# A change to a kernel

A Trainium2 kernel in Tile for eight cores. Each change is traced through the code before it is run; then its result is given, and at the end why.

## The inputs

From the reference program:

~~~python
kernel_name = 'mk_conv_preact_d1_conv_nchw256_54c41c'
~~~

The reference program's inputs, by name, type and shape, before any split over the cores:

~~~text
x: bfloat16 [64, 256, 28, 28]
L0_conv_M: bfloat16 [256, 256, 3, 3]
L0_conv_Z: bfloat16 [8, 256, 256, 3, 3]
L0_conv_alpha: bfloat16 [256, 1, 1]
L0_conv_rv: bfloat16 [1, 8]
~~~

## The kernel

This version passes the check below.

~~~python
import numpy as np
from concourse import mybir
from concourse.libnrt import PhysicalAddress, logical_to_physical_core_id
from concourse.replica_groups import get_dma_mask_from_physical
CORES = ("core_a", "core_b", "hbm")
BF = mybir.dt.bfloat16
F32 = mybir.dt.float32
ALU = mybir.AluOpType
ACT = mybir.ActivationFunctionType
AX = mybir.AxisListType
GROUPS = [list(range(8))]
SLOTS = 6
ROUNDS = 20
NI = 8
HW = 784
T = 14
W = 28
ORDER = (0, 3, 1, 2)
def input_shard_spec():
    return {
        "x": (CORES, None, None, None),
        "L0_conv_M": (CORES, None, None, None),
        "L0_conv_Z": (None, CORES, None, None, None),
    }
def _tables():
    p = np.arange(128)
    c = np.zeros((128, 224), np.float32)
    c[:, :128] = np.where(p[:, None] // 8 == p[None, :] // 8, -1.0, 0.0)
    for b in range(3):
        for j in range(32):
            c[32 * b + j, 128 + 32 * b + j] = 1.0
    return c
def kernel(tc, ins, outs):
    nc = tc.nc
    x, M, Z = ins["x"], ins["L0_conv_M"], ins["L0_conv_Z"]
    alpha, rv = ins["L0_conv_alpha"], ins["L0_conv_rv"]
    out = outs[0]
    tab_d = nc.inline_tensor(_tables(), name="tables")
    from contextlib import ExitStack
    with ExitStack() as st:
        const = st.enter_context(tc.sbuf_pool(name="const", bufs=1))
        upool = st.enter_context(tc.sbuf_pool(name="u", bufs=3))
        rpool = st.enter_context(tc.sbuf_pool(name="r", bufs=2))
        tmp = st.enter_context(tc.sbuf_pool(name="tmp", bufs=2))
        opool = st.enter_context(tc.sbuf_pool(name="o", bufs=3))
        psum = st.enter_context(tc.psum_pool(name="ps", bufs=2))
        zt = [const.tile([96, 3, 1152], BF, name=f"zt{ic}") for ic in range(2)]
        xt = [const.tile([128, 2, HW], BF, name=f"x{i}") for i in range(NI)]
        tab = const.tile([128, 224], F32, name="tab")
        neg = const.tile([128, 128], BF, name="neg")
        rvb = const.tile([96, 8], BF, name="rvb")
        rvx = const.tile([96, 9], F32, name="rvx")
        pk = const.tile([96, 2, 32], F32, name="pk")
        rsel = const.tile([96, 3, 32], BF, name="rsel")
        al_b = const.tile([128, 2], BF, name="al_b")
        al = const.tile([128, 2], F32, name="al")
        zero = const.tile([128, 512], BF, name="zero")
        sg0 = const.tile([128, 1], BF, name="sg0")
        g1 = const.tile([128, 32, 6], BF, name="g1")
        gsum = const.tile([128, 32, 6], BF, name="gsum")
        wmine = [const.tile([128, 32, 6], BF, name=f"wm{q}") for q in range(4)]
        wall = [const.tile([128, 256, 6], BF, name=f"wall{q}") for q in range(4)]
        slots = [const.tile([128, 7, HW], BF, name=f"slot{k}") for k in range(SLOTS)]
        zf = Z.rearrange("k o i a b -> (k o) (i a b)")
        mf = M.rearrange("o i a b -> o (i a b)")
        def load_x(eng, i):
            eng.dma_start(xt[i][:], x[i].rearrange("(h p) a b -> p h (a b)", p=128))
        st.enter_context(tc.manual_schedule())
        nc.vector.memset(zero[:], 0.0)
        nc.sync.dma_start(tab[:], tab_d[:])
        nc.scalar.dma_start(rvb[:], rv[0:1, :].to_broadcast([96, 8]))
        for ic in range(2):
            cols = slice(ic * 1152, ic * 1152 + 1152)
            nc.sync.dma_start(zt[ic][0:32, 0, :], mf[:, cols])
            nc.sync.dma_start(zt[ic][32:96, 0, :], zf[0:64, cols])
            nc.sync.dma_start(zt[ic][:, 1:3, :], zf[64:256, cols].rearrange("(g p) f -> p g f", p=96))
        load_x(nc.sync, 0)
        load_x(nc.sync, 1)
        with nc.allow_non_contiguous_dma(reason="two values per partition"):
            nc.gpsimd.dma_start(al_b[:], alpha.rearrange("(h p) a b -> p (h a b)", p=128))
        cc = st.enter_context(tc.collective(
            replica_groups=GROUPS, shared_outs=[w[:] for w in wall] + [s[:] for s in slots],
            sems=4 + 2 * ROUNDS - SLOTS))
        nc.scalar.activation(sg0[:], zero[:, 0:1], ACT.Sign)
        warm = psum.tile([128, 512], F32, name="warm", tag="B0")
        for k in range(9):
            nc.tensor.matmul(warm[:], zero[:, 0:128], zero[:], start=True, stop=True)
        nc.vector.memset(rvx[:, 0:1], 1.0)
        nc.vector.tensor_copy(rvx[:, 1:9], rvb[:])
        for g in range(3):
            v = 3 * g
            blk = lambda b: tab[0:96, 128 + 32 * b:160 + 32 * b]
            nc.vector.tensor_scalar(pk[:, 0], blk(0), rvx[:, v:v + 1], None, op0=ALU.mult)
            nc.vector.scalar_tensor_tensor(pk[:, 1], blk(1), rvx[:, v + 1:v + 2], pk[:, 0],
                                           op0=ALU.mult, op1=ALU.add)
            nc.vector.scalar_tensor_tensor(rsel[:, g, :], blk(2), rvx[:, v + 2:v + 3], pk[:, 1],
                                           op0=ALU.mult, op1=ALU.add)
        nc.vector.tensor_copy(neg[:], tab[:, 0:128])
        wps = psum.tile([128, 2, 512], F32, name="wps", tag="A")
        for ic in range(2):
            for tap in range(9):
                for g in range(3):
                    nc.tensor.matmul(
                        wps[:, ic, tap * 32:tap * 32 + 32],
                        zt[ic][:, g, tap::9],
                        rsel[:, g, :],
                        start=(g == 0), stop=(g == 2),
                    )
            for ky, dst in ((0, wmine[0]), (2, wmine[3]), (1, g1)):
                nc.scalar.activation(
                    dst[:, :, 3 * ic:3 * ic + 3].rearrange("p j k -> p k j"),
                    wps[:, ic, 96 * ky:96 * ky + 96].rearrange("p (k j) -> p k j", j=32), ACT.Sign)
        def gather(q):
            inc = cc.remote_dma_broadcast_einops(
                wall[q][:].rearrange("p (r j) c -> p r (j c)", r=8),
                wmine[q][:].rearrange("p j c -> p (j c)"),
                remote_sem=cc.sems[q], repeat="R p f -> S p R f")
            cc.wait_inc(cc.sems[q], inc, acquire=[wall[q][:]])
        gather(0)
        gather(3)
        nc.vector.tensor_tensor(gsum[:], wmine[0][:], wmine[3][:], op=ALU.add)
        nc.vector.tensor_tensor(gsum[:], gsum[:], g1[:], op=ALU.add)
        nc.vector.tensor_scalar(wmine[1][:], gsum[:], 0.5, None, op0=ALU.mult)
        gather(1)
        nc.vector.tensor_tensor(wmine[2][:], wmine[1][:], g1[:], op=ALU.subtract)
        gather(2)
        nc.vector.tensor_copy(al[:], al_b[:])
        def sums_on_pe(i):
            mps = psum.tile([128, 2, 112], F32, name="mps", tag="B1")
            for ic in range(2):
                for c in range(7):
                    nc.tensor.matmul(mps[:, ic, :], neg[:], xt[i][:, ic, c * 112:c * 112 + 112],
                                     start=(c == 0), stop=(c == 6))
            return mps
        def reduced(mps):
            nsum = tmp.tile([128, 2], F32, name="nsum")
            nc.vector.tensor_reduce(nsum[:], mps[:], axis=AX.X, op=ALU.add)
            return nsum
        def sums_on_act(i):
            part = tmp.tile([128, 2], F32, name="part")
            junk = rpool.tile([128, HW], BF, name="junk", tag="junk")
            for ic in range(2):
                nc.scalar.activation(junk[:], xt[i][:, ic, :], ACT.Copy, accum_out=part[:, ic:ic + 1])
            return part
        def signs(i, nsum):
            r = rpool.tile([128, 2, HW], BF, name="r")
            for ic in range(2):
                nc.scalar.activation(r[:, ic, :], xt[i][:, ic, :], ACT.Sign,
                                     bias=nsum[:, ic:ic + 1], scale=float(8 * HW))
            return r
        def transform(r, parts, u=None):
            u = u or upool.tile([128, 2, 4, T, W], BF, name="u")
            rr = r[:].rearrange("p c (t e w) -> p c t e w", t=T, e=2)
            for c in parts:
                ev, od = rr[:, c, :, 0, :], rr[:, c, :, 1, :]
                nc.vector.tensor_tensor(u[:, c, 0, 1:T], od[:, :, 0:T - 1], od[:, :, 1:T], op=ALU.subtract)
                nc.vector.tensor_scalar(u[:, c, 0, 0], od[:, :, 0], -1.0, None, op0=ALU.mult)
                nc.vector.tensor_tensor(u[:, c, 3, 0:T - 1], ev[:, :, 1:T], ev[:, :, 0:T - 1], op=ALU.subtract)
                nc.vector.tensor_scalar(u[:, c, 3, T - 1], ev[:, :, T - 1], -1.0, None, op0=ALU.mult)
                nc.vector.tensor_tensor(u[:, c, 1], od, ev, op=ALU.add)
                nc.vector.tensor_tensor(u[:, c, 2], od, ev, op=ALU.subtract)
            return u
        spans = {1: (slice(0, W), slice(0, W)), 0: (slice(1, W), slice(0, W - 1)),
                 2: (slice(0, W - 1), slice(1, W))}
        def conv(i, oh, u, part=None, t0=0, t1=T):
            m = t1 - t0
            pa = psum.tile([128, 2, 512], F32, name="pa", tag="A")
            pb = [psum.tile([128, T, W], F32, name=f"pb{k}", tag=f"B{k}") for k in range(2)]
            dst = {
                1: pa[:, 0, 0:m * W].rearrange("p (t w) -> p t w", t=m),
                2: pa[:, 1, 0:m * W].rearrange("p (t w) -> p t w", t=m),
                0: pb[0][:, 0:m], 3: pb[1][:, 0:m],
            }
            nsum = None
            order = ORDER if i == 0 else (1, 2, 0, 3)
            for pos in order:
                if part is not None and pos == order[-1]:
                    nc.tensor.matmul(pa[:, 1, 400:402], tab[:, 0:128], part[:], start=True, stop=True)
                n = 0
                for ic in range(2):
                    for kx in (1, 0, 2):
                        so, si = spans[kx]
                        nc.tensor.matmul(
                            dst[pos][:, :, so],
                            wall[pos][:, 128 * oh:128 * oh + 128, ic * 3 + kx],
                            u[:, ic, pos, t0:t1, si],
                            start=(n == 0), stop=(n == 5),
                        )
                        n += 1
            return pa, pb
        def nsum_of(pa):
            nsum = tmp.tile([128, 2], F32, name="nsum")
            nc.vector.tensor_copy(nsum[:], pa[:, 1, 400:402])
            return nsum
        def output(i, oh, pa, pb, t0=0, t1=T):
            m = t1 - t0
            f = m * W
            ot = opool.tile([128, HW], BF, name="ot")
            c12 = tmp.tile([128, 2, 392], F32, name="c12")
            nc.scalar.activation(c12[:, :, 0:f], pa[:, :, 0:f], ACT.Copy, scale=al[:, oh:oh + 1])
            sd = tmp.tile([128, 2, 392], F32, name="sd")
            nc.vector.tensor_tensor(sd[:, 0, 0:f], c12[:, 0, 0:f], c12[:, 1, 0:f], op=ALU.add)
            nc.vector.tensor_tensor(sd[:, 1, 0:f], c12[:, 0, 0:f], c12[:, 1, 0:f], op=ALU.subtract)
            t2 = tmp.tile([128, 2, T, W], F32, name="t2")
            xr = xt[i][:, oh, :].rearrange("p (t e w) -> p t e w", t=T, e=2)
            for k in range(2):
                nc.vector.scalar_tensor_tensor(
                    t2[:, k, 0:m], pb[k][:, 0:m], al[:, oh:oh + 1], xr[:, t0:t1, k, :],
                    op0=ALU.mult, op1=ALU.add)
            nc.vector.tensor_tensor(
                ot[:, 0:2 * f].rearrange("p (t e w) -> p e t w", t=m, e=2),
                t2[:, :, 0:m], sd[:, :, 0:f].rearrange("p e (t w) -> p e t w", t=m), op=ALU.add)
            return ot
        o5 = out.rearrange("(r i) (h p) a b -> i h p r (a b)", r=8, p=128)
        credits, rounds = [], []
        def deliver(i, oh, ot, t0=0, t1=T):
            n = len(rounds)
            rounds.append(None)
            slot = slots[n % SLOTS]
            px = slice(2 * W * t0, 2 * W * t1)
            f = 2 * W * (t1 - t0)
            if n >= SLOTS:
                cc.wait_inc(cc.sems[4 + ROUNDS + n - SLOTS], credits[n - SLOTS], block_collective=True)
            for arm in tc.SwitchCoreId([mybir.EngineType.Pool, mybir.EngineType.SP], n=256):
                rank = arm.logical % 8
                root = arm.logical - rank
                def phys(r):
                    return logical_to_physical_core_id(root + r, arm.node_id_4, trn_type="TRN2")
                mask = [get_dma_mask_from_physical(phys(r), phys(0)) for r in range(8)]
                if rank:
                    dpa = PhysicalAddress.from_phys(phys(0), node_id=arm.node_id_4)
                    cc.remote_dma(slot[:, rank - 1, 0:f], ot[:, 0:f], remote_sem=cc.sems[4 + n],
                                  pid=dpa.pnc, routing_id=dpa.rid, dma_engine_mask=mask[rank])
                else:
                    nc.sync.dma_start(o5[i, oh, :, 0, px], ot[:, 0:f])
                    cc.wait_inc(cc.sems[4 + n], sum(bin(m).count("1") for m in mask[1:]), acquire=[slot[:, :, 0:f]])
                    nc.sync.dma_start(o5[i, oh, :, 1:8, px], slot[:, :, 0:f])
            if n + SLOTS < ROUNDS:
                credit = cc.remote_sem_update_broadcast(cc.sems[4 + ROUNDS + n], release=[slot[:]])
                credits.append(credit.ins.remote_sem_inc())
        both, each = [slice(0, 2)], [slice(0, 1), slice(1, 2)]
        quarters = [(0, 0, 7), (0, 7, T), (1, 0, 7), (1, 7, T)]
        halves = [(0, 0, T), (1, 0, T)]
        m0, m1 = sums_on_pe(0), sums_on_pe(1)
        r0 = signs(0, reduced(m0))
        load_x(nc.scalar, 2)
        us = {0: transform(r0, each[:1])}
        r1 = signs(1, reduced(m1))
        load_x(nc.scalar, 3)
        load_x(nc.scalar, 4)
        transform(r0, each[1:], us[0])
        steps = [(i, k) for i in range(NI) for k in (quarters if i in (0, NI - 1) else halves)]
        part = nsum = None
        acc = {}
        def start(s, part=None):
            i, (oh, t0, t1) = steps[s]
            acc[s] = conv(i, oh, us[i], part, t0, t1)
        def finish(s):
            i, (oh, t0, t1) = steps[s]
            deliver(i, oh, output(i, oh, *acc.pop(s), t0, t1), t0, t1)
        start(0)
        for s, (i, k) in enumerate(steps):
            nxt = s + 1 < len(steps)
            if i == 0 and s == 1:
                part = sums_on_act(2)
                load_x(nc.scalar, 5)
            if nxt and steps[s + 1][0] == i:
                start(s + 1, part if i == 0 and s == 1 else None)
            first = s == 0 or steps[s - 1][0] != i
            if first and 0 < i < NI - 2:
                nsum = nsum_of(acc[s][0])
            if s == 2:
                r2 = signs(2, nsum_of(acc[s][0]))
            finish(s)
            if i == 0:
                if s == 0:
                    us[1] = transform(r1, both)
                if s == 3:
                    us[2] = transform(r2, both)
            elif first and i < NI - 2:
                us[i + 2] = transform(signs(i + 2, nsum), both)
            if nxt and steps[s + 1][0] != i:
                part = sums_on_act(i + 3) if i + 3 < NI else None
                if i == 0:
                    load_x(nc.scalar, 6)
                if i == 1:
                    load_x(nc.scalar, 7)
                start(s + 1, part)
~~~

## The check

Each version is built for the chip and then run in the instruction-level simulator with its race detector on. The run must end, and the outputs must be finite and agree with the reference within bounds. A version can fail by a data race, a semaphore race, a deadlock, NaN or inf, wrong values, a read of memory that it has not written, or a refusal by the build. The simulator fills memory that was never written with NaN and refuses most reads of bytes that still belong to an earlier tile. Tile gives a tile its slot at its first write; tiles of one tag take their slots in the order in which the code first writes them, while other ready work may be reordered; a deadlock over slots is found when the kernel is built. The race detector takes semaphore waits and drains, with what follows from them, as order. Queue order serves between TensorE's matmuls and transposes, except in the row-tile case below; on another engine it does not order a compute instruction's write after an earlier compute instruction's read, whatever the distance. It also counts as data races, when nothing orders them, two engines on one PSUM bank and 32-partition quadrant, reads included; two matmuls from different row tiles of one tiling mode into one bank and quadrant; and two Pool instructions in which different Q7 cores both read or both write the same 16 partitions, the cores being counted from each operand's start partition. A wait on an engine's compute instruction covers its earlier compute instructions. Most reads of SBUF or PSUM bytes last written under another tensor's name are refused, padding included.

## Change 1, to the kernel above

~~~diff
--- before.py
+++ after.py
@@ -5,6 +5,7 @@
 CORES = ("core_a", "core_b", "hbm")
 BF = mybir.dt.bfloat16
 F32 = mybir.dt.float32
+F16 = mybir.dt.float16
 ALU = mybir.AluOpType
 ACT = mybir.ActivationFunctionType
 AX = mybir.AxisListType
@@ -148,18 +149,20 @@
                 nc.scalar.activation(r[:, ic, :], xt[i][:, ic, :], ACT.Sign,
                                      bias=nsum[:, ic:ic + 1], scale=float(8 * HW))
             return r
-        def transform(r, parts, u=None):
-            u = u or upool.tile([128, 2, 4, T, W], BF, name="u")
+        def new_u():
+            return upool.tile([128, 2, 4, T, W], BF, name="u")
+        def transform(r, u, c, which=(0, 3, 1, 2)):
             rr = r[:].rearrange("p c (t e w) -> p c t e w", t=T, e=2)
-            for c in parts:
-                ev, od = rr[:, c, :, 0, :], rr[:, c, :, 1, :]
-                nc.vector.tensor_tensor(u[:, c, 0, 1:T], od[:, :, 0:T - 1], od[:, :, 1:T], op=ALU.subtract)
-                nc.vector.tensor_scalar(u[:, c, 0, 0], od[:, :, 0], -1.0, None, op0=ALU.mult)
-                nc.vector.tensor_tensor(u[:, c, 3, 0:T - 1], ev[:, :, 1:T], ev[:, :, 0:T - 1], op=ALU.subtract)
-                nc.vector.tensor_scalar(u[:, c, 3, T - 1], ev[:, :, T - 1], -1.0, None, op0=ALU.mult)
-                nc.vector.tensor_tensor(u[:, c, 1], od, ev, op=ALU.add)
-                nc.vector.tensor_tensor(u[:, c, 2], od, ev, op=ALU.subtract)
-            return u
+            ev, od = rr[:, c, :, 0, :], rr[:, c, :, 1, :]
+            for pos in which:
+                if pos == 0:
+                    nc.vector.tensor_tensor(u[:, c, 0, 1:T], od[:, :, 0:T - 1], od[:, :, 1:T], op=ALU.subtract)
+                    nc.vector.tensor_scalar(u[:, c, 0, 0], od[:, :, 0], -1.0, None, op0=ALU.mult)
+                elif pos == 3:
+                    nc.vector.tensor_tensor(u[:, c, 3, 0:T - 1], ev[:, :, 1:T], ev[:, :, 0:T - 1], op=ALU.subtract)
+                    nc.vector.tensor_scalar(u[:, c, 3, T - 1], ev[:, :, T - 1], -1.0, None, op0=ALU.mult)
+                else:
+                    nc.vector.tensor_tensor(u[:, c, pos], od, ev, op=ALU.add if pos == 1 else ALU.subtract)
         spans = {1: (slice(0, W), slice(0, W)), 0: (slice(1, W), slice(0, W - 1)),
                  2: (slice(0, W - 1), slice(1, W))}
         def conv(i, oh, u, part=None, t0=0, t1=T):
@@ -196,20 +199,19 @@
             m = t1 - t0
             f = m * W
             ot = opool.tile([128, HW], BF, name="ot")
-            c12 = tmp.tile([128, 2, 392], F32, name="c12")
-            nc.scalar.activation(c12[:, :, 0:f], pa[:, :, 0:f], ACT.Copy, scale=al[:, oh:oh + 1])
-            sd = tmp.tile([128, 2, 392], F32, name="sd")
+            c12 = tmp.tile([128, 2, 392], F16, name="c12")
+            nc.scalar.copy(c12[:, :, 0:f], pa[:, :, 0:f])
+            sd = tmp.tile([128, 2, 392], F16, name="sd")
             nc.vector.tensor_tensor(sd[:, 0, 0:f], c12[:, 0, 0:f], c12[:, 1, 0:f], op=ALU.add)
             nc.vector.tensor_tensor(sd[:, 1, 0:f], c12[:, 0, 0:f], c12[:, 1, 0:f], op=ALU.subtract)
             t2 = tmp.tile([128, 2, T, W], F32, name="t2")
-            xr = xt[i][:, oh, :].rearrange("p (t e w) -> p t e w", t=T, e=2)
             for k in range(2):
-                nc.vector.scalar_tensor_tensor(
-                    t2[:, k, 0:m], pb[k][:, 0:m], al[:, oh:oh + 1], xr[:, t0:t1, k, :],
-                    op0=ALU.mult, op1=ALU.add)
-            nc.vector.tensor_tensor(
-                ot[:, 0:2 * f].rearrange("p (t e w) -> p e t w", t=m, e=2),
-                t2[:, :, 0:m], sd[:, :, 0:f].rearrange("p e (t w) -> p e t w", t=m), op=ALU.add)
+                nc.vector.tensor_tensor(
+                    t2[:, k, 0:m], pb[k][:, 0:m], sd[:, k, 0:f].rearrange("p (t w) -> p t w", t=m), op=ALU.add)
+            nc.vector.scalar_tensor_tensor(
+                ot[:, 0:2 * f].rearrange("p (t e w) -> p e t w", t=m, e=2), t2[:, :, 0:m], al[:, oh:oh + 1],
+                xt[i][:, oh, :].rearrange("p (t e w) -> p e t w", t=T, e=2)[:, :, t0:t1],
+                op0=ALU.mult, op1=ALU.add)
             return ot
         o5 = out.rearrange("(r i) (h p) a b -> i h p r (a b)", r=8, p=128)
         credits, rounds = [], []
@@ -238,51 +240,53 @@
             if n + SLOTS < ROUNDS:
                 credit = cc.remote_sem_update_broadcast(cc.sems[4 + ROUNDS + n], release=[slot[:]])
                 credits.append(credit.ins.remote_sem_inc())
-        both, each = [slice(0, 2)], [slice(0, 1), slice(1, 2)]
+        both, c0, c1 = slice(0, 2), slice(0, 1), slice(1, 2)
         quarters = [(0, 0, 7), (0, 7, T), (1, 0, 7), (1, 7, T)]
         halves = [(0, 0, T), (1, 0, T)]
-        m0, m1 = sums_on_pe(0), sums_on_pe(1)
-        r0 = signs(0, reduced(m0))
-        load_x(nc.scalar, 2)
-        us = {0: transform(r0, each[:1])}
-        r1 = signs(1, reduced(m1))
-        load_x(nc.scalar, 3)
-        load_x(nc.scalar, 4)
-        transform(r0, each[1:], us[0])
         steps = [(i, k) for i in range(NI) for k in (quarters if i in (0, NI - 1) else halves)]
-        part = nsum = None
-        acc = {}
-        def start(s, part=None):
+        acc, rs, us, parts = {}, {}, {}, {}
+        def start(s):
             i, (oh, t0, t1) = steps[s]
-            acc[s] = conv(i, oh, us[i], part, t0, t1)
+            acc[s] = conv(i, oh, us[i], parts.get(s), t0, t1)
         def finish(s):
             i, (oh, t0, t1) = steps[s]
             deliver(i, oh, output(i, oh, *acc.pop(s), t0, t1), t0, t1)
+        plan = {2: (1, 2, 3, 4), 3: (3, 4, 5, 6)}
+        for j in range(4, NI):
+            plan[j] = tuple(2 * j - 3 + k for k in range(4))
+        m0, m1 = sums_on_pe(0), sums_on_pe(1)
+        rs[0] = signs(0, reduced(m0))
+        load_x(nc.scalar, 2)
+        us[0] = new_u()
+        transform(rs[0], us[0], c0, (0,))
+        transform(rs[0], us[0], c1, (0,))
+        transform(rs[0], us[0], both, (3,))
+        rs[1] = signs(1, reduced(m1))
+        load_x(nc.scalar, 3)
+        load_x(nc.scalar, 4)
+        transform(rs[0], us[0], both, (1, 2))
         start(0)
-        for s, (i, k) in enumerate(steps):
-            nxt = s + 1 < len(steps)
-            if i == 0 and s == 1:
-                part = sums_on_act(2)
-                load_x(nc.scalar, 5)
-            if nxt and steps[s + 1][0] == i:
-                start(s + 1, part if i == 0 and s == 1 else None)
-            first = s == 0 or steps[s - 1][0] != i
-            if first and 0 < i < NI - 2:
-                nsum = nsum_of(acc[s][0])
-            if s == 2:
-                r2 = signs(2, nsum_of(acc[s][0]))
-            finish(s)
-            if i == 0:
-                if s == 0:
-                    us[1] = transform(r1, both)
-                if s == 3:
-                    us[2] = transform(r2, both)
-            elif first and i < NI - 2:
-                us[i + 2] = transform(signs(i + 2, nsum), both)
-            if nxt and steps[s + 1][0] != i:
-                part = sums_on_act(i + 3) if i + 3 < NI else None
-                if i == 0:
-                    load_x(nc.scalar, 6)
-                if i == 1:
-                    load_x(nc.scalar, 7)
-                start(s + 1, part)
+        for s in range(len(steps)):
+            for j, p in plan.items():
+                if p[0] == s:
+                    parts[p[1]] = sums_on_act(j)
+                    if j + 3 < NI:
+                        load_x(nc.scalar, j + 3)
+            if s + 1 < len(steps):
+                start(s + 1)
+            for j, p in plan.items():
+                if p[1] == s:
+                    nsum = nsum_of(acc[s][0])
+                    finish(s)
+                    rs[j] = signs(j, nsum)
+            if s in acc:
+                finish(s)
+            if s == 0:
+                us[1] = new_u()
+                transform(rs[1], us[1], both)
+            for j, p in plan.items():
+                if p[2] == s:
+                    us[j] = new_u()
+                    transform(rs[j], us[j], c0)
+                if p[3] == s:
+                    transform(rs[j], us[j], c1)
~~~

### Trace

1. The diff, hunk by hunk.
 - `F16` is a new dtype name.
 - `new_u()` takes the `u` tile out of `transform`. `transform(r, u, c, which)` now writes a chosen set of positions for one channel slice.
 - `output`: `c12` and `sd` become fp16, and `nc.scalar.copy` replaces the scaled activation. `t2` becomes `pb[k] + sd[k]`, and one `scalar_tensor_tensor` writes `ot` from `t2`, `al` and `xt`.
 - The driver: a `plan` table of four step numbers per image, with dicts `rs`, `us`, `parts`; `start` reads `parts.get(s)`. `deliver`, `conv` and the pools are unchanged.

2. Step numbering. Image 0 has four quarters, s = 0..3. Images 1 to 6 have two halves each, s = 4..15. Image 7 has s = 16..19. That is 20 steps, equal to `ROUNDS`. The plan gives 2:(1,2,3,4), 3:(3,4,5,6), 4:(5,6,7,8), 5:(7,8,9,10), 6:(9,10,11,12), 7:(11,12,13,14).

3. Is each `finish` called once, in order? At s = 2, `p[1] == s` for j = 2, so `finish(2)` pops `acc[2]`; then `if s in acc` is false. At s = 3 no `p[1]` matches (those are 2, 4, 6, 8, 10, 12), so the later `finish` runs. At s = 19 there is no `start(20)`, and the later `finish` runs again. Rounds therefore run 0..19 as before, with the same slots and credits: n = 6 waits on `credits[0]`, n = 19 on `credits[13]`, and 14 credits exist because `n + 6 < 20`. The collective order stays intact.

4. Is `parts` present when `conv` needs it? At s = 1, `parts[2] = sums_on_act(2)` comes before `start(2)`. At s = 3 `parts[4]` comes before `start(4)`; at s = 11 `parts[12]` before `start(12)`. Each key is written one line group before its reader. `nsum_of(acc[s][0])` runs only at those keys, so `pa[:, 1, 400:402]` is always written by the `part` matmul of that same `pa`.

5. Could that matmul damage another group in the bank? For s = 2 the order is `ORDER`, whose last entry is 2, so the `part` matmul precedes position 2's own `start=True` group in `pa[:, 1]`. For later keys the order is (1, 2, 0, 3), so position 2's group is already complete. The Trainium skill's PSUM page says `first_mm` clears bits and not data, so both results survive. Columns 400:402 lie outside 0:392.

6. Are the x tiles loaded before use? `load_x` covers 0, 1 on sync, then 2, 3, 4; the loop loads 5 at s = 1, 6 at s = 3, 7 at s = 5, while j = 5 tests `8 < 8` and stops. First reads: x5 at s = 7, x6 at s = 9, x7 at s = 11. All eight are written under their own names first.

7. `u` slots, three. `us[2]` is first written at s = 3 in the third slot. `us[3]` at s = 5 takes that of `us[0]`, last read by `start(3)` at s = 2. `us[4]` at s = 7 takes that of `us[1]`, last read by `start(5)` at s = 4. `us[7]` at s = 13 takes that of `us[4]`, last read by `start(11)` at s = 10. No tile waits for a reader written later.

8. Is every `u` byte written before conv? Image 0: position 0 for c0 and c1, position 3 for both, then 1 and 2 for both, all ahead of `start(0)`. Position 0 writes rows 1:14 and row 0; position 3 writes rows 0:13 and row 13. Image 2: c0 at s = 3, c1 at s = 4, and `start(6)` at s = 5. Image 7: c0 at 13, c1 at 14, `start(16)` at 15. Coverage is complete.

9. `r` slots, two. `rs[2]` at s = 2 takes r0's slot, last read before `start(0)`. `rs[3]` at s = 4 takes r1's, read at s = 0. `rs[4]` at s = 6 takes that of `rs[2]`, whose c1 read is at s = 4. `rs[7]` at s = 12 takes that of `rs[5]`, whose last read is at s = 10. These clear.

10. PSUM slots. Tag A holds two tiles of two banks; B0 and B1 two of one bank: eight banks. `start(s + 1)` runs with `acc[s]` open, two live sets. `start(s + 2)` comes only after `finish(s)`. The `mps` tiles in B1 are reduced before `start(0)`, and `wps` is read long before `start(1)`. No cycle appears.

11. fp16 values. `wall` holds multiples of one half up to 1.5 and `u` integers up to 2. Products are multiples of 0.5, summed over 768 terms with a spread of some tens. Fp16 holds multiples of 0.5 exactly up to 1024, so `c12` and `sd` lose nothing for ordinary data, and 65504 is beyond the worst sum of 2304. The algebra `al * (pb + sd) + x` equals the former sum.

12. Operand legality in `output`. The new `tensor_tensor` has one PSUM input, `pb[k]`, and one SBUF input, `sd`; the PSUM page allows one. The copy reads `pa` on ScalarE and writes SBUF. Start partitions are all 0. `sd` is written over 0:f before it is read over 0:f.

13. The final `scalar_tensor_tensor` deserves suspicion: its output and `xt` view are `p e t w` with element steps 28, 56 and 1, so three free dims that cannot merge; `t2` merges to two. Before, this instruction had at most two free dims, while the plain `tensor_tensor` wrote the three-dim `ot`. The Trainium skill's page on DVE scalar operands says the layout of three 3-D patterns has no room for an immediate, which makes a limit here conceivable. It names that layout for TT only, and the Trainium skill does not say what pattern rank the scalar form takes. The question stays open as a build risk; no printed line shows a refusal.

14. Cross-engine hazards. `nsum_of` on VectorE and `nc.scalar.copy` on ScalarE both read `pa`'s second bank. They are ordinary accesses of one tile, which the framework orders by bank. `ot` is written whole by one instruction over 0:2f, and `deliver` sends exactly 0:f with its f = 2·W·(t1−t0), the same range.

15. Weighing. Schedule, slots, coverage and numbers all close. The riskiest new access is the three-free-dim `scalar_tensor_tensor`, whose bytes are closed by `t2[:, :, 0:m]` being written for both k just before it; its rank is the remaining doubt and would surface as a build refusal. The forecast is a pass, with that refusal as the main alternative.

Verdict before the run: it passes the check (chance of passing: 66 in 100).

### Result

The version was refused by the build.

~~~text
AssertionError: scalar_tensor_tensor: in1 lowers to [[1568, 128], [28, 2], [56, 7], [1, 28]], which has 3 free dimensions of more than one element; the compiler back end takes at most two besides the partition dimension (contiguous dimensions merge: slice or rearrange the operand so that they do, or issue one scalar_tensor_tensor per outer index) (the compiler back end: "ScalarTensorTensor instruction requires 2D or 3D inputs")
~~~

## Trying a fix

Step 13 found this rank limit. The message's in1 is the `xt[i]` view: [1568, 128] its partitions, [28, 2] the halves `e`, [56, 7] the seven rows of a quarter, [1, 28] `w`. The output `ot` has the same unmergeable free dims. One instruction per `k` leaves two on both and keeps the fused form.

~~~diff
--- before.py
+++ after.py
@@ -209,8 +209,10 @@
                 nc.vector.tensor_tensor(
                     t2[:, k, 0:m], pb[k][:, 0:m], sd[:, k, 0:f].rearrange("p (t w) -> p t w", t=m), op=ALU.add)
-            nc.vector.scalar_tensor_tensor(
-                ot[:, 0:2 * f].rearrange("p (t e w) -> p e t w", t=m, e=2), t2[:, :, 0:m], al[:, oh:oh + 1],
-                xt[i][:, oh, :].rearrange("p (t e w) -> p e t w", t=T, e=2)[:, :, t0:t1],
-                op0=ALU.mult, op1=ALU.add)
+            xr = xt[i][:, oh, :].rearrange("p (t e w) -> p t e w", t=T, e=2)
+            orr = ot[:, 0:2 * f].rearrange("p (t e w) -> p t e w", t=m, e=2)
+            for k in range(2):
+                nc.vector.scalar_tensor_tensor(
+                    orr[:, :, k, :], t2[:, k, 0:m], al[:, oh:oh + 1], xr[:, t0:t1, k, :],
+                    op0=ALU.mult, op1=ALU.add)
             return ot
         o5 = out.rearrange("(r i) (h p) a b -> i h p r (a b)", r=8, p=128)
~~~

Each operand now has at most two free dims: rows of step 56 and 28 contiguous elements for `ot` and `xt`, one contiguous run for `t2`. The two writes cover disjoint alternate rows and together fill 0:2f before `deliver` reads it. No tile is added. The plain `tensor_tensor` forms with three free dims already built before the change. What remains is a fault in the new step order or fp16 path that the refusal hid; steps 3 to 11 make that unlikely. Chance of passing: 91 in 100.

The patched version passed the check.

The run confirms that splitting by `k` removes the refusal and that the new step order and the fp16 path pass; the patched version was not run on a chip. The patch cures the fault for the check. It gives up only the single final instruction: `output` issues two `scalar_tensor_tensor` calls, while `al` still multiplies the sum of `pb` and `sd` once. No other printed `scalar_tensor_tensor` needs mending. The text before the run says that step 13 found the rank limit; step 13 only suspected one and left it open, and the build's message gave it.

## Why change 1 failed

The deciding rule comes from the build's message: a `scalar_tensor_tensor` operand may have at most two free dimensions of more than one element once contiguous ones have merged. Before the change, one instruction per `k` read `xr[:, t0:t1, k, :]`, which has two, and wrote `t2[:, k, 0:m]`, which is contiguous. The write in e, t, w order to `ot` was left to a plain `tensor_tensor`.

On a chip. The build refuses this version, so no program exists and nothing reaches a chip.

The trace in hindsight. Step 13 stood at the fault. It read the rank correctly and saw that the earlier instruction had at most two free dims, but left the question as a "build risk". Step 15 then forecast a pass with that refusal as the main alternative, and that weighing was the false step.

The passing code already held a pointer: a loop over `k` for `scalar_tensor_tensor`, and the e, t, w write given to `tensor_tensor`. That is suggestive, not proof; the exact limit is stated by the message. The patched version returns to that loop.

The sentence that step 13 cited concerns immediates in a TT layout. Here `al[:, oh:oh + 1]` is a pointer scalar, so it decided nothing about rank. Step 12 is headed as operand legality but checks memory, start partition and written range, not rank.

To carry over. Lower each tensor operand of a `scalar_tensor_tensor` to steps and counts, above all when a change fuses per-index calls into one over a rearranged view. More than two free dimensions of more than one element left after merging are refused by the build.
